# A change to a kernel

A Trainium2 kernel in raw Bass. Each change is traced through the code before it is run; then its result is given, and at the end why.

## The inputs

From the reference program:

~~~python
kernel_name = 'mk_perceiver_d1_seqx_r2_65d88d'
~~~

The reference program's inputs, by name, type and shape:

~~~text
x: float32 [1, 512, 512]
ctx_1024: float32 [1, 8192, 512]
L0_xattn_Wq: float32 [512, 1024]
L0_xattn_bq: float32 [1024]
L0_xattn_Wk: float32 [512, 1024]
L0_xattn_bk: float32 [1024]
L0_xattn_Wv: float32 [512, 1024]
L0_xattn_bv: float32 [1024]
L0_xattn_Wo: float32 [1024, 512]
L0_xattn_bo: float32 [512]
L0_attn_norm1_w: float32 [512]
L0_attn_norm2_w: float32 [512]
L0_attn_in_proj_w: float32 [2048, 512]
L0_attn_conv_w: float32 [1024, 1, 4]
L0_attn_conv_b: float32 [1024]
L0_attn_x_proj_w: float32 [64, 1024]
L0_attn_dt_proj_w: float32 [1024, 32]
L0_attn_dt_proj_b: float32 [1024]
L0_attn_A_log: float32 [1024, 16]
L0_attn_D: float32 [1024]
L0_attn_out_proj_w: float32 [512, 1024]
L0_attn_w1: float32 [2048, 512]
L0_attn_w3: float32 [2048, 512]
L0_attn_w2: float32 [512, 2048]
L0_ffn_router_w: float32 [16, 512]
L0_ffn_gate_up_w: float32 [16, 512, 1024]
L0_ffn_down_w: float32 [16, 512, 512]
L0_ffn_shared_gate_w: float32 [1024, 512]
L0_ffn_shared_up_w: float32 [1024, 512]
L0_ffn_shared_down_w: float32 [512, 1024]
~~~

## The kernel

This version passes the check below. Parts that the changes do not touch are left out, as marked.

~~~python
import math
import numpy as np
import concourse.bass as bass
from concourse import mybir
from contextlib import ExitStack
F32 = mybir.dt.float32
F16 = mybir.dt.float16
ALU = mybir.AluOpType
ACT = mybir.ActivationFunctionType
AX = mybir.AxisListType
P = 128
T = 512
D = 512
TT = T // P
DC = D // P
SA = 16.0
SW = 256.0
class Chain:
    def __init__(self, eng, sem):
        self.eng, self.sem, self.n = eng, sem, 0
# ... lines 21 to 23 left out
    def wait(self):
        self.eng.wait_ge(self.sem, self.n)
# ... lines 26 to 36 left out
    def sb(self, name, shape, dt=F32):
        return self.ctx.enter_context(self.nc.sbuf_tensor(f"{self.prefix}_{name}", shape, dt))
    def ps(self, name, shape, dt=F32):
        return self.ctx.enter_context(self.nc.psum_tensor(f"{self.prefix}_{name}", shape, dt))
    def sem(self, name):
        self.sems.append(self.nc.alloc_semaphore(f"{self.prefix}_{name}"))
        return self.sems[-1]
def identity(nc, pool, tile, made):
    nc.gpsimd.memset(tile[:, :], 0.0).then_inc(made, 1)
    pool.wait_ge(made, 1)
    nc.gpsimd.affine_select(out=tile[:, :], in_=tile[:, :], compare_op=ALU.not_equal, fill=1.0,
                            base=0, pattern=[[-1, P]], channel_multiplier=1).then_inc(made, 1)
NH = 16
DH = 64
S = 8192
CK = 512
NCK = S // CK
# ... lines 54 to 60 stand in the diff
        N = NH * DH
        xs = m.sb("xs", [P, TT, D])
        rows = Rows(m)
        xn = m.sb("xn", [P, TT, D])
        xh, xl = (m.sb(n, [P, DC, T], F16) for n in ("xh", "xl"))
        wf = [m.sb(f"wf{i}", [P, DC, N // 2]) for i in range(3)]
        wh, wl = (m.sb(n, [P, DC, N], F16) for n in ("wh", "wl"))
        bqc, bqs = m.sb("bqc", [P, PAIRS]), m.sb("bqs", [P, PAIRS])
        qf = m.sb("qf", [P, 4, T])
        qh, ql = (m.sb(n, [P, PAIRS, T], F16) for n in ("qh", "ql"))
        ident = m.sb("ident", [P, P])
        xT = m.ps("xT", [P, DC, T])
        qp = m.ps("qp", [P, 4, T])
# ... lines 74 to 85 left out
        def _(sp):
            sp.dma_start(xs[:, :, :], x.rearrange("(t p) d -> p t d", p=P)).then_inc(x_in, 16)
            for n, (w, cols) in enumerate(halves):
                if n >= 3:
                    sp.wait_ge(wl_ready, n - 2)
                src = (wq, wk, wv)[w].rearrange("(c p) n -> p c n", p=P)
                sp.dma_start(wf[n % 3][:, :, :], src[:, :, cols]).then_inc(w_in[n % 3], 16)
                if n == 1:
                    sp.dma_start(bqc[:, :], bq).then_inc(b_in, 16)
            sp.wait_ge(qh_ready, PAIRS)
            sp.dma_start(q_dram[0].rearrange("(j p) t -> p j t", p=P), qh[:, :, :]).then_inc(q_out, 16)
            sp.wait_ge(ql_ready, PAIRS)
            sp.dma_start(q_dram[1].rearrange("(j p) t -> p j t", p=P), ql[:, :, :]).then_inc(q_out, 16)
            sp.wait_ge(q_out, 32)
        @block.gpsimd
        def _(pool):
            identity(nc, pool, ident, made)
            pool.wait_ge(made, 2)
            nc.gpsimd.memset(keep.qz[0][DH:P, :, :], 0.0).then_inc(zero, 1)
            pool.wait_ge(zero, 1)
            nc.gpsimd.memset(keep.qz[1][0:DH, :, :], 0.0).then_inc(zero, 1)
        @block.scalar
        def _(act):
            def split(n):
                w, cols = halves[n]
                act.wait_ge(w_in[n % 3], 16 * (n // 3 + 1))
                nc.scalar.activation(his[w][:, :, cols], wf[n % 3][:, :, :], ACT.Copy, scale=SW).then_inc(wh_ready, 1)
            split(0)
            act.wait_ge(var_ready, 1)
            nc.scalar.activation(rows.sd[:, :], rows.var[:, :], ACT.Sqrt).then_inc(sd_ready, 1)
            split(1)
            for c in range(DC):
                act.wait_ge(xT_ready, c + 1)
                nc.scalar.activation(xh[:, c, :], xT[:, c, :], ACT.Copy, scale=SA).then_inc(xh_ready, 1)
            split(2)
            act.wait_ge(b_ready, 1)
            for j in range(PAIRS):
# ... lines 123 to 128 left out
                for e in range(2):
                    half = slice(e * DH, (e + 1) * DH)
                    nc.scalar.activation(keep.qz[e][half, j, :], qf[half, j % 4, :], ACT.Copy)
                nc.scalar.activation(qh[:, j, :], qf[:, j % 4, :], ACT.Copy).then_inc(qh_ready, 1)
# ... lines 133 to 135 left out
        def _(dve):
# ... lines 137 to 143 left out
            row_factor(nc, dve, own, xs, *rows.all, var_ready, sd_ready, 1, 1e-5, False)
            for t in range(TT):
                nc.vector.tensor_scalar(xn[:, t, :], xs[:, t, :], rows.mv[:, t, 0:1], rows.rs[:, t:t + 1],
# ... lines 147 to 156 left out
            for j in range(PAIRS):
                dve.wait_ge(qh_ready, j + 1)
                nc.vector.tensor_tensor(ql[:, j, :], qf[:, j % 4, :], qh[:, j, :],
# ... lines 160 to 163 left out
        def _(pe):
# ... lines 165 to 170 left out
            for j in range(PAIRS):
                if j >= 4:
                    pe.wait_ge(qf_ready, j - 3)
                cols = slice(j * P, (j + 1) * P)
                product(nc, qp[:, j % 4, :], [p for c in range(DC) for p in
                                              three(wh[:, c, cols], wl[:, c, cols], xh[:, c, :], xl[:, c, :])]
                        ).then_inc(q_ready, 1)
LOG_P_MAX = math.log(256.0)
ONE_K = 256.0
SCORE = 1.0 / (SA * SA * 8)
def context_keys_values(nc, keep, ctxT, bk, kd, vd, m_dram, wpack, wsplit):
    with ExitStack() as ctx:
        m = Space(nc, ctx, "kv")
        cf = [m.sb(f"cf{i}", [P, DC, CK]) for i in range(2)]
        ch, cl = ([m.sb(f"{n}{i}", [P, DC, CK], F16) for i in range(2)] for n in ("ch", "cl"))
        bkc, bks = m.sb("bkc", [P, PAIRS]), m.sb("bks", [P, PAIRS])
# ... lines 187 to 202 stand in the diff
        ch_ready, cl_ready = m.sem("ch_ready"), m.sem("cl_ready")
        k_ready, s1_ready = m.sem("k_ready"), m.sem("s1_ready")
        kf_ready, kl_ready, vl_ready, s1_max = m.sem("kf_ready"), m.sem("kl_ready"), m.sem("vl_ready"), m.sem("s1_max")
        tl_ready, v_ready = m.sem("tl_ready"), m.sem("v_ready")
        kh_ready, vh_ready = m.sem("kh_ready"), m.sem("vh_ready")
        k_out = [m.sem(f"k_out{i}") for i in range(2)]
        v_out = [m.sem(f"v_out{i}") for i in range(2)]
        mr_ready, negm_ready, mt_ready, mrow_ready, m_out = (
            m.sem(n) for n in ("mr_ready", "negm_ready", "mt_ready", "mrow_ready", "m_out"))
        block = ctx.enter_context(nc.Block())
# ... lines 213 to 239 stand in the diff
        def _(pool):
            identity(nc, pool, ident, made)
        @block.scalar
        def _(act):
# ... lines 244 to 252 stand in the diff
                    nc.scalar.activation(kf[:, n % 4, :], kp[:, n % 2, :], ACT.Identity,
                                         bias=bks[:, n:n + 1], scale=1.0 / SW).then_inc(kf_ready, 1)
                    act.wait_ge(kf_ready, PAIRS * g + n + 1 + 2)
                    nc.scalar.activation(ksh[par][:, n, :], kf[:, n % 4, :], ACT.Copy).then_inc(kh_ready, 1)
                    act.wait_ge(v_ready, VT * g + n + 2)
                    kt, half = n // 2, n % 2
                    nc.scalar.activation(
# ... lines 260 to 274 stand in the diff
                    for hd in range(2):
                        act.dma_start(kd[s].rearrange("d (j e) n -> d j e n", e=2)[:, :, hd, bass.ds(g * CK, CK)],
                                      ks[par][hd * DH:(hd + 1) * DH, :, :]).then_inc(k_out[par], 16)
# ... lines 278 to 294 stand in the diff
        def _(dve):
            dve.sem_inc(kf_ready, 2)
# ... lines 297 to 352 stand in the diff
            nc.vector.tensor_scalar(negm[:, :], mr[:, :], -1.0 / ONE_K, LOG_P_MAX / SCORE / ONE_K, ALU.mult,
# ... lines 354 to 371 stand in the diff
                    pe.wait_ge(kf_ready, PAIRS * g + n + 1)
                    cols = slice(n * P, (n + 1) * P)
# ... lines 374 to 395 stand in the diff
RING = 8
LAG = 3
HP = KT // 2
PARTS = (slice(0, P), slice(DH, P), slice(0, P))
NQ = 4
def attention(nc, q_dram, m_dram, kd, vd, o_parts):
    with ExitStack() as ctx:
        m = Space(nc, ctx, "at")
        qh = m.sb("qh", [P, NH * T], F16)
        ql = m.sb("ql", [P, NH * T], F16)
        k_cur = m.sb("k_cur", [P, S], F16)
        k_one = m.sb("k_one", [P, S], F16)
        vs = m.sb("vs", [P, KT, P], F16)
        ones = m.sb("ones", [P, 32], F16)
        pf = m.sb("pf", [P, RING, 2, T])
        ph, pl = (m.sb(n, [P, RING, 2, T], F16) for n in ("ph", "pl"))
        parts = m.sb("parts", [P, 3, T])
        st = m.ps("st", [P, 2, 2, T])
        acc = m.ps("acc", [P, 3, T])
        q_in, const_ready = m.sem("q_in"), m.sem("const_ready")
        k_in = [m.sem(f"k_in{i}") for i in range(NQ)]
        v_in = [m.sem(f"v_in{i}") for i in range(NQ)]
        st_ready, pf_ready, ph_ready, ph_own = (m.sem(n) for n in ("st_ready", "pf_ready", "ph_ready", "ph_own"))
        pl_ready, pv_done, acc_read, o_out = (m.sem(n) for n in ("pl_ready", "pv_done", "acc_read", "o_out"))
        block = ctx.enter_context(nc.Block())
        QP = HP // NQ
        QK = S // NQ
        DVE_HI = 3
# ... lines 424 to 433 stand in the diff
                    sp.dma_start(k[at:at + DH, cols],
                                 kd[s].rearrange("d h n -> d (h n)")[:, bass.ds(n * S + q * QK, QK)]).then_inc(k_in[q], 16)
            def load_values(n, q):
# ... lines 437 to 445 stand in the diff
                    load_keys(h + 1, q)
                    sp.wait_ge(pv_done, h * HP + QP * (q + 1) + RING)
                    load_values(h + 1, q)
            sp.wait_ge(o_out, 48 * NH + 48)
        @block.gpsimd
        def _(pool):
            own = Chain(pool, const_ready)
            own.done(nc.gpsimd.memset(ones[:, :], 1.0))
# ... lines 454 to 468 stand in the diff
                g = h * HP + s
                act.wait_ge(pf_ready, g + 1)
                act.wait_ge(pv_done, g + 1)
                nc.scalar.activation(ph[:, s % RING, :, :], pf[:, s % RING, :, :], ACT.Copy).then_inc(ph_ready, 1)
            def pair(h, s):
                g = h * HP + s
                act.wait_ge(st_ready, g + 1)
                act.wait_ge(pl_ready, g + 1)
                nc.scalar.activation(pf[:, s % RING, :, :], st[:, s % 2, :, :], ACT.Exp,
                                     scale=SCORE).then_inc(pf_ready, 1)
# ... lines 479 to 494 stand in the diff
            dve.sem_inc(pv_done, RING)
            dve.sem_inc(acc_read, 3)
            dve.sem_inc(o_out, 48)
            def pair(h, s):
                g = h * HP + s
                if s % 4 == DVE_HI:
                    dve.wait_ge(pf_ready, g + 1)
                    dve.wait_ge(pv_done, g + 1)
                    nc.vector.tensor_copy(ph[:, s % RING, :, :], pf[:, s % RING, :, :]).then_inc(ph_own, 1)
                    dve.wait_ge(ph_own, h * (HP // 4) + s // 4 + 1)
                else:
# ... lines 506 to 533 stand in the diff
                    pe.wait_ge(pf_ready, g - 1)
                q = bass.ds((h + ahead) * T, T)
                for e in range(2):
                    tile = slice((2 * w + e) * P, (2 * w + e + 1) * P)
                    nc.tensor.matmul(st[:, s % 2, e, :], k_cur[:, tile], qh[:, q], start=True, stop=False)
                    last = nc.tensor.matmul(st[:, s % 2, e, :], k_one[:, tile], ql[:, q], start=False, stop=True)
                last.then_inc(st_ready, 1)
                if s >= LAG:
# ... lines 542 to 548 stand in the diff
    O = (0, 2)
    IN = (2, 4)
    W1 = (6, 4)
    W3 = (10, 4)
    W2 = (14, 4)
    OUT = (18, 2)
    SMALL = (20, 1)
def load_split(eng, wsplit, where, hi, lo, sem):
    at, n = where
    for s, t in enumerate((hi, lo)):
        eng.dma_start(t, wsplit[s][:, at:at + n, :].rearrange("p w n -> p (w n)")).then_inc(sem, 16)
UNSCALE = 1.0 / (SA * SW)
def row_factor(nc, dve, own, src, st, mv, var, sd, rs, tmp, var_ready, sd_ready, n, eps, rms):
    for t in range(TT):
        own.inc(nc.vector.bn_stats(st[:, t, :], src[:, t, :]))
# ... lines 564 to 585 left out
def transpose_rows(nc, src, dst, ident, ready):
    for c in range(DC):
        for t in range(TT):
            last = nc.tensor.transpose(dst[:, c, t * P:(t + 1) * P], src[:, t, c * P:(c + 1) * P], ident[:, :])
        last.then_inc(ready, 1)
def product(nc, out, pairs, start=True, stop=True):
    for n, (a, b) in enumerate(pairs):
        last = nc.tensor.matmul(out, a, b, start=(start and n == 0), stop=(stop and n == len(pairs) - 1))
    return last
def three(ah, al, bh, bl):
    return [(ah, bh), (ah, bl), (al, bh)]
def project_attention(nc, keep, x, o_parts, r_dram, bv, bo, n1w, wsplit):
    with ExitStack() as ctx:
        m = Space(nc, ctx, "pa")
        a0, a1, a2 = (m.sb(f"a{i}", [P, PAIRS, T]) for i in range(3))
        rb = m.sb("rb", [P, PAIRS, T])
        dn = m.sb("dn", [P, 4, DH])
        oh, ol = (m.sb(n, [P, PAIRS, T], F16) for n in ("oh", "ol"))
        woh, wol = (m.sb(n, [P, PAIRS, D], F16) for n in ("woh", "wol"))
        bvc, bvs, nw, nws = (m.sb(n, [P, k]) for n, k in (("bvc", PAIRS), ("bvs", PAIRS), ("nw", DC), ("nws", DC)))
        bob, xs, h = m.sb("bob", [P, D]), m.sb("xs", [P, TT, D]), m.sb("h", [P, TT, D])
        rows = Rows(m)
# ... lines 608 to 617 left out
        def _(sp):
            for e in range(4):
                sp.dma_start(dn[:, e, :], o_parts[2][e * 32].rearrange("(p c) -> p c", p=P)).then_inc(den_in, 16)
            for hd in range(2):
                for n, (dst, rows_) in enumerate(((a0, 0), (a1, DH), (a2, DH))):
                    src = o_parts[n // 2][rows_:rows_ + DH, :].rearrange("p (j e t) -> p j e t", e=2, t=T)
                    sp.dma_start(dst[hd * DH:(hd + 1) * DH, :, :], src[:, :, hd, :]).then_inc(parts_in, 16)
# ... lines 625 to 628 left out
            load_split(sp, wsplit, W.O, woh.rearrange("p j d -> p (j d)"), wol.rearrange("p j d -> p (j d)"), w_in)
# ... lines 630 to 632 left out
            for hd in range(2):
                src = r_dram.rearrange("(j e t) -> j e t", e=2, t=T)[:, hd, :].partition_broadcast(DH)
                sp.dma_start(rb[hd * DH:(hd + 1) * DH, :, :], src).then_inc(rb_in, 16)
# ... lines 636 to 640 left out
        def _(act):
            for j in range(PAIRS):
                act.wait_ge(s_ready, j + 1)
                nc.scalar.activation(oh[:, j, :], a0[:, j, :], ACT.Copy).then_inc(oh_ready, 1)
            for n in range(2):
                act.wait_ge(var_ready, n + 1)
                nc.scalar.activation(rows.sd[:, :], rows.var[:, :], ACT.Sqrt).then_inc(sd_ready, 1)
            act.wait_ge(small_in, 64)
            for c in range(DC):
                act.wait_ge(hT_ready, c + 1)
                nc.scalar.activation(keep.hh[:, c, :], hT[:, c, :], ACT.Copy, scale=nws[:, c:c + 1]).then_inc(hh_ready, 1)
        @block.vector
        def _(dve):
# ... lines 654 to 668 left out
            for j in range(PAIRS):
                nc.vector.tensor_scalar(a0[:, j, :], a0[:, j, :], bvs[:, j:j + 1], None, ALU.add).then_inc(s_ready, 1)
            for j in range(PAIRS):
# ... lines 672 to 678 left out
            row_factor(nc, dve, own, keep.x1, *rows.all, var_ready, sd_ready, 1, 1e-5, False)
            for t in range(TT):
                own.inc(nc.vector.tensor_scalar(keep.a[:, t, :], keep.x1[:, t, :], rows.mv[:, t, 0:1],
                                                rows.rs[:, t:t + 1], ALU.subtract, ALU.mult))
            own.wait()
            row_factor(nc, dve, own, keep.a, *rows.all, var_ready, sd_ready, 2, 1e-6, True)
            for t in range(TT):
                nc.vector.tensor_scalar(h[:, t, :], keep.a[:, t, :], rows.rs[:, t:t + 1], None,
# ... lines 687 to 692 left out
        def _(pe):
            pe.wait_ge(made, 2)
            pe.wait_ge(w_in, 32)
            pe.wait_ge(ol_ready, PAIRS)
            for t in range(TT):
                tok = slice(t * P, (t + 1) * P)
                product(nc, yp[:, t, :], [p for j in range(PAIRS)
# ... lines 700 to 704 left out
DIC = DI // P
DS = 16
DR = 32
def mamba_inputs(nc, keep, convw, convb, dtb, xd_dram, wsplit):
    with ExitStack() as ctx:
        m = Space(nc, ctx, "mi")
        wh, wl = (m.sb(n, [P, DC, 2 * DI], F16) for n in ("wh", "wl"))
        sh, sl = (m.sb(n, [P, WC], F16) for n in ("sh", "sl"))
        xp = m.sb("xp", [P, DIC, T + 3])
        cw, cb, db = m.sb("cw", [P, DIC, 4]), m.sb("cb", [P, DIC]), m.sb("db", [P, DIC])
        xih, xil = (m.sb(n, [P, DIC, T], F16) for n in ("xih", "xil"))
        xd = m.sb("xd", [2 * DS + DR, T])
        dh, dl = (m.sb(n, [DR, T], F16) for n in ("dh", "dl"))
# ... lines 718 to 730 left out
        def _(sp):
            load_split(sp, wsplit, W.IN, wh.rearrange("p c n -> p (c n)"), wl.rearrange("p c n -> p (c n)"), w_in)
# ... lines 733 to 735 left out
            load_split(sp, wsplit, W.SMALL, sh[:, :], sl[:, :], small_in)
# ... lines 737 to 743 left out
        def _(act):
            for f in range(2 * DIC):
                act.wait_ge(p_ready, f + 1)
                if f < DIC:
                    nc.scalar.activation(xp[:, f, 3:], zp[:, f % 4, :], ACT.Copy, scale=UNSCALE).then_inc(p_read, 1)
# ... lines 749 to 752 left out
            for f in range(DIC):
# ... lines 754 to 756 left out
                nc.scalar.activation(xih[:, f, :], keep.xin[:, f, :], ACT.Copy, scale=SA).then_inc(xih_ready, 1)
            act.wait_ge(xd_ready, 1)
            nc.scalar.activation(xd[:, :], xdp[:, :], ACT.Copy, scale=UNSCALE).then_inc(xd_read, 1)
            act.wait_ge(xd_read, 1)
            nc.scalar.activation(dh[:, :], xd[0:DR, :], ACT.Copy, scale=SA).then_inc(dh_ready, 1)
# ... lines 762 to 818 left out
def mamba_scan(nc, keep, a_log, dskip, xd_dram):
    HN = 4
    PASSES = DS // HN
    with ExitStack() as ctx:
# ... lines 823 to 848 left out
        def _(act):
            def high(f):
                act.wait_ge(y_ready, f + 1)
                nc.scalar.activation(keep.yh[:, f, :], y[:, f % 2, :], ACT.Copy, scale=SA).then_inc(yh_ready, 1)
# ... lines 853 to 856 left out
            for i, (f, q) in enumerate(passes):
                if i >= 2:
                    act.wait_ge(scanned, i - 1)
                for n in range(HN):
                    s = q * HN + n
                    last = nc.scalar.activation(da[i % 2][:, n, 1:], keep.delta[:, f, 1:], ACT.Exp,
                                                scale=aneg[:, f, s:s + 1])
                last.then_inc(da_ready, 1)
# ... lines 865 to 868 left out
        def _(dve):
# ... lines 870 to 883 left out
            for i, (f, q) in enumerate(passes):
# ... lines 885 to 905 left out
        def _(pe):
            pe.wait_ge(made, 2)
            for i, (f, q) in enumerate(passes):
# ... lines 909 to 911 left out
                for n in range(HN):
                    last = nc.tensor.matmul(yp[:, f % 2, :], ident[:, :], hs[i % 2][:, n, :],
                                            start=(q == 0 and n == 0), stop=(q == PASSES - 1 and n == HN - 1))
                last.then_inc(summed, 1)
def mamba_output(nc, keep, n2w, wsplit):
    with ExitStack() as ctx:
        m = Space(nc, ctx, "mo")
        wh, wl = (m.sb(n, [P, DIC, D], F16) for n in ("wh", "wl"))
        nw, nws, h = m.sb("nw", [P, DC]), m.sb("nws", [P, DC]), m.sb("h", [P, TT, D])
        rows = Rows(m)
# ... lines 922 to 930 left out
        def _(sp):
            load_split(sp, wsplit, W.OUT, wh.rearrange("p c n -> p (c n)"), wl.rearrange("p c n -> p (c n)"), w_in)
# ... lines 933 to 937 left out
        def _(act):
            act.wait_ge(var_ready, 1)
            nc.scalar.activation(rows.sd[:, :], rows.var[:, :], ACT.Sqrt).then_inc(sd_ready, 1)
            act.wait_ge(nws_ready, 1)
            for c in range(DC):
                act.wait_ge(hT_ready, c + 1)
                nc.scalar.activation(keep.hh[:, c, :], hT[:, c, :], ACT.Copy, scale=nws[:, c:c + 1]).then_inc(hh_ready, 1)
        @block.vector
        def _(dve):
# ... lines 947 to 955 left out
            row_factor(nc, dve, own, keep.a, *rows.all, var_ready, sd_ready, 1, 1e-6, True)
            for t in range(TT):
                nc.vector.tensor_scalar(h[:, t, :], keep.a[:, t, :], rows.rs[:, t:t + 1], None,
# ... lines 959 to 976 left out
def gated_mlp(nc, keep, wsplit):
    with ExitStack() as ctx:
        m = Space(nc, ctx, "gm")
        w1h, w1l, w3h, w3l = (m.sb(n, [P, DC, DF], F16) for n in ("w1h", "w1l", "w3h", "w3l"))
        w2h, w2l = (m.sb(n, [P, DFC, D], F16) for n in ("w2h", "w2l"))
        sg, mf = m.sb("sg", [P, 2, T]), m.sb("mf", [P, 2, T])
        mh, ml = (m.sb(n, [P, DFC, T], F16) for n in ("mh", "ml"))
        rows = Rows(m)
# ... lines 985 to 992 left out
        def _(sp):
            load_split(sp, wsplit, W.W1, w1h.rearrange("p c n -> p (c n)"), w1l.rearrange("p c n -> p (c n)"), w_in)
            load_split(sp, wsplit, W.W3, w3h.rearrange("p c n -> p (c n)"), w3l.rearrange("p c n -> p (c n)"), w_in)
            load_split(sp, wsplit, W.W2, w2h.rearrange("p c n -> p (c n)"), w2l.rearrange("p c n -> p (c n)"), w2_in)
        @block.scalar
        def _(act):
            for f in range(DFC):
# ... lines 1000 to 1003 left out
                if f:
                    act.wait_ge(mf_ready, f)
                    nc.scalar.activation(mh[:, f - 1, :], mf[:, (f - 1) % 2, :], ACT.Copy).then_inc(mh_ready, 1)
            act.wait_ge(mf_ready, DFC)
            nc.scalar.activation(mh[:, DFC - 1, :], mf[:, (DFC - 1) % 2, :], ACT.Copy).then_inc(mh_ready, 1)
            act.wait_ge(var_ready, 1)
            nc.scalar.activation(rows.sd[:, :], rows.var[:, :], ACT.Sqrt).then_inc(sd_ready, 1)
        @block.vector
        def _(dve):
# ... lines 1013 to 1034 left out
            row_factor(nc, dve, own, keep.x1, *rows.all, var_ready, sd_ready, 1, 1e-5, False)
            for t in range(TT):
                own.inc(nc.vector.tensor_scalar(keep.a[:, t, :], keep.x1[:, t, :], rows.mv[:, t, 0:1],
                                                rows.rs[:, t:t + 1], ALU.subtract, ALU.mult))
# ... lines 1039 to 1064 left out
def route(nc, keep, gates, wsplit):
    with ExitStack() as ctx:
        m = Space(nc, ctx, "ro")
        rh, rl = (m.sb(n, [P, DC, NE], F16) for n in ("rh", "rl"))
# ... lines 1069 to 1071 left out
        top, first = m.sb("top", [P, TT]), m.sb("first", [P, TT])
# ... lines 1073 to 1079 left out
        def _(sp):
            at = DIC * 64
            for s, r in enumerate((rh, rl)):
                sp.dma_start(r.rearrange("p c n -> p (c n)"), wsplit[s][:, W.SMALL[0], at:at + DC * NE]).then_inc(w_in, 16)
# ... lines 1084 to 1090 left out
        def _(act):
            for c in range(DC):
                act.wait_ge(hT_ready, c + 1)
                nc.scalar.activation(keep.hh[:, c, :], hT[:, c, :], ACT.Copy, scale=SA).then_inc(hh_ready, 1)
# ... lines 1095 to 1097 left out
        def _(dve):
# ... lines 1099 to 1108 left out
            def pick(src, dst):
                own.done(nc.vector.reduce_max(top[:, :], src[:, :, :], AX.X))
                own.done(nc.vector.tensor_tensor(eq[:, :, :], src[:, :, :], top[:, :].unsqueeze(2).to_broadcast(shape),
                                                 ALU.is_equal))
                own.done(nc.vector.tensor_tensor(eq[:, :, :], eq[:, :, :], rank[:, :, :], ALU.mult))
                own.done(nc.vector.reduce_max(first[:, :], eq[:, :, :], AX.X))
                own.done(nc.vector.tensor_tensor(dst[:, :, :], eq[:, :, :], first[:, :].unsqueeze(2).to_broadcast(shape),
# ... lines 1116 to 1134 left out
def experts(nc, keep, gates, gate_up, down, out):
    with ExitStack() as ctx:
# ... lines 1137 to 1139 left out
        gh, gl = ([m.sb(f"{n}{i}", [P, DC, 2 * EH], F16) for i in range(2)] for n in ("gh", "gl"))
        dh, dl = ([m.sb(f"{n}{i}", [P, EHC, D], F16) for i in range(2)] for n in ("dh", "dl"))
        sg, mf = m.sb("sg", [P, EHC, T]), m.sb("mf", [P, EHC, T])
        mh, ml = ([m.sb(f"{n}{i}", [P, EHC, T], F16) for i in range(2)] for n in ("mh", "ml"))
# ... lines 1144 to 1152 left out
        def _(sp):
            def load(e, par):
                sp.dma_start(gf[par][:, :, :], gate_up.rearrange("(e c p) n -> p e c n", p=P, c=DC)[:, bass.ds(e, 1), :, :]
                             .rearrange("p o c n -> p (o c) n")).then_inc(w_in[par], 16)
                sp.dma_start(df[par][:, :, :], down.rearrange("(e c p) n -> p e c n", p=P, c=EHC)[:, bass.ds(e, 1), :, :]
# ... lines 1158 to 1160 left out
            with sp.Fori(0, NX // 2 - 1) as i:
# ... lines 1162 to 1165 left out
        def loop(eng, body):
            body(0, 0, 0, "first")
            with eng.Fori(0, NX // 2 - 1) as i:
                body(i * 2 + 1, 1, i, "inner")
                body(i * 2 + 2, 0, i + 1, "inner")
            body(NX - 1, 1, NX // 2 - 1, "last")
        @block.scalar
        def _(act):
            def split(e, par, turn):
                act.wait_ge(w_in[par], (turn + 1) * 32)
                nc.scalar.activation(gh[par][:, :, :], gf[par][:, :, :], ACT.Copy, scale=SW).then_inc(wh_ready, 1)
                nc.scalar.activation(dh[par][:, :, :], df[par][:, :, :], ACT.Copy, scale=SW).then_inc(wh_ready, 1)
            def high(e, par, j):
                act.wait_ge(mf_ready, e * EHC + j + 1 + 2)
                nc.scalar.activation(mh[par][:, j, :], mf[:, j, :], ACT.Copy).then_inc(mh_ready, 1)
            def body(e, par, turn, kind):
                for j in range(EHC):
# ... lines 1183 to 1186 left out
                    if j == 2 and kind != "last":
                        if kind != "first":
# ... lines 1189 to 1194 left out
        def _(dve):
            dve.sem_inc(sg_ready, 2)
            dve.sem_inc(mf_ready, 2)
            dve.sem_inc(o_read, TT)
# ... lines 1199 to 1207 left out
            def add(e):
                for t in range(TT):
                    dve.wait_ge(o_ready, e * TT + t + 1)
                    dve.wait_ge(o_read, e * TT + t + 1)
                    nc.vector.scalar_tensor_tensor(keep.x1[:, t, :], op[:, t, :], gates[:, t, bass.ds(e, 1)],
                                                   keep.x1[:, t, :], ALU.mult, ALU.add).then_inc(o_read, 1)
            def body(e, par, turn, kind):
                for j in range(EHC):
                    dve.wait_ge(u_ready, e * EHC + j + 1)
                    dve.wait_ge(sg_ready, e * EHC + j + 1 + 2)
                    dve.wait_ge(ml_ready, e * EHC) if kind != "first" else None
# ... lines 1219 to 1222 left out
                    if j == 2:
                        if kind != "first":
                            add(e - 1)
                        if kind != "last":
# ... lines 1227 to 1232 left out
        def _(pe):
# ... lines 1234 to 1241 left out
            def body(e, par, turn, kind):
                pe.wait_ge(wl_ready, e * 2 + 2)
                for j in range(EHC):
                    for half, bank, free, ready in ((0, gp, sg_ready, g_ready), (1, up, mf_ready, u_ready)):
                        cols = slice(half * EH + j * P, half * EH + (j + 1) * P)
# ... lines 1247 to 1251 left out
                    if j == 1 and kind != "first":
# ... lines 1253 to 1261 left out
def program(nc, x, ctxT, wq, bq, wk, bk, wv, bv, bo, n1w, n2w, convw, convb, dtb, a_log, dskip, wpack, gate_up,
# ... lines 1263 to 1265 left out
    q_dram = scratch("q_dram", [2, NH * DH, T], F16)
    kd = scratch("kd", [2, DH, NH, S], F16)
    vd = scratch("vd", [NH, P, S], F16)
    wsplit = scratch("wsplit", [2, P, WT, WC], F16)
    o_parts = scratch("o_parts", [3, P, NH * T])
    m_dram = scratch("m_dram", [NH * T], F16)
    r_dram = scratch("r_dram", [NH * T])
    xd_dram = scratch("xd_dram", [2 * DS, T])
    with ExitStack() as outer:
        m = Space(nc, outer, "first")
        keep = Keep()
        keep.wkh, keep.wkl, keep.wvh, keep.wvl = (m.sb(n, [P, DC, NH * DH], F16) for n in ("wkh", "wkl", "wvh", "wvl"))
        keep.qz = [m.sb(f"qz{i}", [P, PAIRS, T], F16) for i in range(2)]
        latent_queries(nc, keep, x, wq, bq, wk, wv, q_dram)
        context_keys_values(nc, keep, ctxT, bk, kd, vd, m_dram, wpack, wsplit)
    attention(nc, q_dram, m_dram, kd, vd, o_parts)
    with ExitStack() as outer:
        m = Space(nc, outer, "keep")
        keep = Keep()
        keep.x1, keep.a = m.sb("x1", [P, TT, D]), m.sb("a", [P, TT, D])
        keep.hh, keep.hl = m.sb("hh", [P, DC, T], F16), m.sb("hl", [P, DC, T], F16)
        gates = m.sb("gates", [P, TT, NX])
        project_attention(nc, keep, x, o_parts, r_dram, bv, bo, n1w, wsplit)
        with ExitStack() as inner:
            m = Space(nc, inner, "mamba")
            keep.xin, keep.zs, keep.delta = (m.sb(n, [P, DIC, T]) for n in ("xin", "zs", "delta"))
            keep.yh, keep.yl = (m.sb(n, [P, DIC, T], F16) for n in ("yh", "yl"))
            mamba_inputs(nc, keep, convw, convb, dtb, xd_dram, wsplit)
            mamba_scan(nc, keep, a_log, dskip, xd_dram)
            mamba_output(nc, keep, n2w, wsplit)
# ... lines 1296 to 1300 left out
def layout(inputs):
# ... lines 1302 to 1305 left out
    def rows(w):
# ... lines 1307 to 1317 left out
    out = dict(
# ... lines 1319 to 1322 left out
        wpack=packed.reshape(P, WT, WC).transpose(1, 0, 2), gate_up=gate_up, down=down)
# ... lines 1324 to 1335 left out
~~~

## The check

Each version is built for the chip and then run in the instruction-level simulator with its race detector on. The run must end, and the outputs must be finite and agree with the reference within bounds. A version can fail by a data race, a semaphore race, a deadlock, NaN or inf, wrong values, a read of memory that it has not written, or a refusal by the build. The simulator fills memory that was never written with NaN and refuses most reads of bytes that still belong to an earlier tile. The race detector takes semaphore waits and drains, with what follows from them, as order. Queue order serves between TensorE's matmuls and transposes, except in the row-tile case below; on another engine it does not order a compute instruction's write after an earlier compute instruction's read, whatever the distance. It also counts as data races, when nothing orders them, two engines on one PSUM bank and 32-partition quadrant, reads included; two matmuls from different row tiles of one tiling mode into one bank and quadrant; and two Pool instructions in which different Q7 cores both read or both write the same 16 partitions, the cores being counted from each operand's start partition. A wait on an engine's compute instruction covers its earlier compute instructions. Most reads of SBUF or PSUM bytes last written under another tensor's name are refused, padding included.

## Change 1, to the kernel above

~~~diff
--- before.py
+++ after.py
@@ -54,7 +54,8 @@
 PAIRS = NH // 2
 KT = S // P
 WC = 2048
-WT = 2 * (NCK - 2)
+TW = 3
+WT = TW * (NCK // 2 - 1)
 def latent_queries(nc, keep, x, wq, bq, wk, wv, q_dram):
     with ExitStack() as ctx:
         m = Space(nc, ctx, "lq")
@@ -187,16 +188,16 @@
         kf = m.sb("kf", [P, 4, CK])
         ksh, ksl = ([m.sb(f"{n}{i}", [P, PAIRS, CK], F16) for i in range(2)] for n in ("ksh", "ksl"))
         vs = [m.sb(f"vs{i}", [P, NH, CK // P, 2 * DH], F16) for i in range(2)]
-        tf = [m.sb(f"tf{i}", [P, WC]) for i in range(2)]
-        th, tl = ([m.sb(f"{n}{i}", [P, WC], F16) for i in range(2)] for n in ("th", "tl"))
+        tf = [m.sb(f"tf{i}", [P, WC]) for i in range(TW)]
+        th, tl = ([m.sb(f"{n}{i}", [P, WC], F16) for i in range(TW)] for n in ("th", "tl"))
         mx = m.sb("mx", [P, NCK * NH * TT])
         mr, negm = m.sb("mr", [P, NH * TT]), m.sb("negm", [P, NH * TT])
         mrow = m.sb("mrow", [NH * TT, P], F16)
         ident = m.sb("ident", [P, P])
         kp, vp = m.ps("kp", [P, 2, CK]), m.ps("vp", [P, 2, CK])
         s1 = m.ps("s1", [P, 4, CK])
-        t_in = [m.sem(f"t_in{i}") for i in range(2)]
-        t_out = [m.sem(f"t_out{i}") for i in range(2)]
+        t_in = [m.sem(f"t_in{i}") for i in range(TW)]
+        t_out = [m.sem(f"t_out{i}") for i in range(TW)]
         th_ready = m.sem("th_ready")
         b_in, b_ready, made = m.sem("b_in"), m.sem("b_ready"), m.sem("made")
         c_in = [m.sem(f"c_in{i}") for i in range(2)]
@@ -213,27 +214,33 @@
         VT = 2 * (CK // P)
         MG = 4
         ctx_v = ctxT.rearrange("(c p) s -> p c s", p=P)
+        def chunks(eng, chunk):
+            chunk(0, 0, 0, None, {})
+            with eng.Fori(0, NCK // 2 - 1) as i:
+                for odd in (1, 0):
+                    chunk(i * 2 + (2 - odd), odd, i + (1 - odd), i, {3: 0, 7: 1} if odd else {5: 2})
+            chunk(NCK - 1, 1, NCK // 2 - 1, None, {})
         @block.sync
         def _(sp):
             for n in range(2):
                 sp.dma_start(cf[n][:, :, :], ctx_v[:, :, n * CK:(n + 1) * CK]).then_inc(c_in[n], 16)
             sp.dma_start(bkc[:, :], bk).then_inc(b_in, 16)
-            def chunk(g, par, at):
-                sp.wait_ge(tl_ready, 2 * g + 2)
-                for e in range(2):
-                    sp.dma_start(tf[e][:, :], wpack[bass.ds(g * 2 + e, 1), :, :]
-                                 .rearrange("o p n -> (o p) n")).then_inc(t_in[e], 16)
-                sp.wait_ge(ch_ready, g + 1)
-                sp.wait_ge(cl_ready, g + 1)
-                sp.dma_start(cf[par][:, :, :], ctx_v[:, :, bass.ds(at + 2 * CK, CK)]).then_inc(c_in[par], 16)
             with sp.Fori(0, NCK // 2 - 1) as i:
-                for par in range(2):
-                    chunk(i * 2 + par, par, i * (2 * CK) + par * CK)
+                for odd in (1, 0):
+                    sp.wait_ge(ch_ready, i * 2 + (2 - odd))
+                    sp.wait_ge(cl_ready, i * 2 + (2 - odd))
+                    sp.dma_start(cf[1 - odd][:, :, :],
+                                 ctx_v[:, :, bass.ds(i * (2 * CK) + (3 - odd) * CK, CK)]).then_inc(c_in[1 - odd], 16)
+                    for e in ((0, 1) if odd else (2,)):
+                        sp.wait_ge(tl_ready, i * TW + e + 1)
+                        sp.dma_start(tf[e][:, :], wpack[bass.ds(i * TW + e, 1), :, :]
+                                     .rearrange("o p n -> (o p) n")).then_inc(t_in[e], 16)
             sp.wait_ge(mrow_ready, 1)
             sp.dma_start(m_dram.rearrange("(r p) -> r p", p=P), mrow[:, :]).then_inc(m_out, 16)
             sp.wait_ge(m_out, 16)
+            for e in range(TW):
+                sp.wait_ge(t_out[e], 32 * (NCK // 2))
             for par in range(2):
-                sp.wait_ge(t_out[par], 32 * (NCK - 1))
                 sp.wait_ge(k_out[par], 64 * (NCK // 2 + 1))
                 sp.wait_ge(v_out[par], 16 * (NCK // 2 + 1))
         @block.gpsimd
@@ -244,9 +251,9 @@
             act.wait_ge(c_in[0], 16)
             nc.scalar.activation(ch[0][:, :, :], cf[0][:, :, :], ACT.Copy, scale=SA).then_inc(ch_ready, 1)
             act.wait_ge(b_ready, 1)
-            def chunk(g, par, i, more, weights):
-                act.wait_ge(k_out[par], 64 * (i + 1))
-                act.wait_ge(v_out[par], 16 * (i + 1))
+            def chunk(g, par, uses, i, tiles):
+                act.wait_ge(k_out[par], 64 * (uses + 1))
+                act.wait_ge(v_out[par], 16 * (uses + 1))
                 for n in range(8):
                     act.wait_ge(k_ready, PAIRS * g + n + 1)
                     act.wait_ge(kl_ready, PAIRS * g + n + 1)
@@ -260,15 +267,15 @@
                         vs[par][:, half * 8:(half + 1) * 8, kt, 0:DH],
                         vp[:, n % 2, :].rearrange("p (h d) -> p h d", d=DH), ACT.Copy,
                         scale=1.0 / SW).then_inc(vh_ready, 1)
-                    if more and n == 1:
+                    if n == 1 and (i is not None or g == 0):
                         nxt = 1 - par
-                        act.wait_ge(c_in[nxt], 16 * (i + 1) + 16 * par)
+                        act.wait_ge(c_in[nxt], 16 * (uses + 1) + 16 * par)
                         nc.scalar.activation(ch[nxt][:, :, :], cf[nxt][:, :, :], ACT.Copy,
                                              scale=SA).then_inc(ch_ready, 1)
-                    if weights and n % 4 == 3:
-                        e = n // 4
-                        act.wait_ge(t_in[e], 16 * (g + 1))
-                        act.wait_ge(t_out[e], 32 * (g + 1))
+                    if n in tiles:
+                        e = tiles[n]
+                        act.wait_ge(t_in[e], 16 * (i + 1))
+                        act.wait_ge(t_out[e], 32 * (i + 1))
                         nc.scalar.activation(th[e][:, :], tf[e][:, :], ACT.Copy, scale=SW).then_inc(th_ready, 1)
                 act.wait_ge(kl_ready, PAIRS * (g + 1) + 4)
                 for s, ks in enumerate((ksh, ksl)):
@@ -278,17 +285,12 @@
                 act.wait_ge(vl_ready, VT * (g + 1) + 2)
                 act.dma_start(vd.rearrange("h p s -> p h s")[:, :, bass.ds(g * CK, CK)],
                               vs[par].rearrange("p h t c -> p h (t c)")).then_inc(v_out[par], 16)
-                if weights:
-                    act.wait_ge(tl_ready, 2 * g + 4)
-                    for e in range(2):
-                        for s, t in enumerate((th, tl)):
-                            act.dma_start(wsplit[s].rearrange("p w n -> p (w n)")[:, bass.ds(g * (2 * WC) + e * WC, WC)],
-                                          t[e][:, :]).then_inc(t_out[e], 16)
-            with act.Fori(0, NCK // 2 - 1) as i:
-                for par in range(2):
-                    chunk(i * 2 + par, par, i, True, True)
-            for par in range(2):
-                chunk(NCK - 2 + par, par, NCK // 2 - 1, par == 0, False)
+                for e in tiles.values():
+                    act.wait_ge(tl_ready, i * TW + e + 1 + TW)
+                    for s, t in enumerate((th, tl)):
+                        act.dma_start(wsplit[s].rearrange("p w n -> p (w n)")[:, bass.ds(i * (TW * WC) + e * WC, WC)],
+                                      t[e][:, :]).then_inc(t_out[e], 16)
+            chunks(act, chunk)
             act.wait_ge(mt_ready, 1)
             nc.scalar.activation(mrow[:, :], kp[0:NH * TT, 0, 0:P], ACT.Copy).then_inc(mrow_ready, 1)
         @block.vector
@@ -297,56 +299,52 @@
             dve.sem_inc(kl_ready, 4)
             dve.sem_inc(vl_ready, 2)
             dve.sem_inc(s1_max, 2)
-            dve.sem_inc(tl_ready, 2)
+            dve.sem_inc(tl_ready, TW)
             dve.sem_inc(v_ready, 1)
             for par in range(2):
                 dve.sem_inc(k_out[par], 64)
                 dve.sem_inc(v_out[par], 16)
-                dve.sem_inc(t_out[par], 32)
+            for e in range(TW):
+                dve.sem_inc(t_out[e], 32)
             dve.wait_ge(b_in, 16)
             nc.vector.tensor_scalar(bks[:, :], bkc[:, :], SA, None, ALU.mult).then_inc(b_ready, 1)
             dve.wait_ge(ch_ready, 1)
             nc.vector.scalar_tensor_tensor(cl[0][:, :, :], cf[0][:, :, :], SA, ch[0][:, :, :],
                                            ALU.mult, ALU.subtract).then_inc(cl_ready, 1)
-            def maxima(g, n, first):
-                for q in (first, first + 1):
-                    dve.wait_ge(s1_ready, g * (PAIRS * MG) + n * MG + q + 1)
-                    at = (2 * n + q // 2) * TT + (q % 2) * 2
+            def maxima(g, n, groups):
+                if n == 0 and isinstance(g, int) and g == 0:
+                    return
+                for q in groups:
+                    dve.wait_ge(s1_ready, g * (PAIRS * MG) + (n - 1) * MG + q + 1)
+                    at = 2 * (n - 1) * TT + q * 2
                     nc.vector.reduce_max(mx[:, bass.ds(g * (NH * TT) + at, 2)], s1[:, (q % 2) * 2:(q % 2) * 2 + 2, :],
                                          AX.X).then_inc(s1_max, 1)
-            def chunk(g, par, i, more, weights):
+            def chunk(g, par, uses, i, tiles):
                 for n in range(8):
-                    if n:
-                        maxima(g, n - 1, 0)
+                    maxima(g, n, (0, 1))
                     dve.wait_ge(kh_ready, PAIRS * g + n + 1)
                     nc.vector.tensor_tensor(ksl[par][:, n, :], kf[:, n % 4, :], ksh[par][:, n, :],
                                             ALU.subtract).then_inc(kl_ready, 1)
-                    if n:
-                        maxima(g, n - 1, 2)
+                    maxima(g, n, (2, 3))
                     dve.wait_ge(vh_ready, VT * g + n + 1)
                     kt, half = n // 2, n % 2
                     hs = slice(half * 8, (half + 1) * 8)
                     nc.vector.scalar_tensor_tensor(
                         vs[par][:, hs, kt, DH:2 * DH], vp[:, n % 2, :].rearrange("p (h d) -> p h d", d=DH),
                         1.0 / SW, vs[par][:, hs, kt, 0:DH], ALU.mult, ALU.subtract).then_inc(vl_ready, 1)
-                    if more and n == 1:
+                    if n == 1 and (i is not None or g == 0):
                         dve.wait_ge(ch_ready, g + 2)
                         nxt = 1 - par
                         nc.vector.scalar_tensor_tensor(cl[nxt][:, :, :], cf[nxt][:, :, :], SA,
                                                        ch[nxt][:, :, :], ALU.mult,
                                                        ALU.subtract).then_inc(cl_ready, 1)
-                    if weights and n % 4 == 3:
-                        e = n // 4
-                        dve.wait_ge(th_ready, 2 * g + e + 1)
+                    if n in tiles:
+                        e = tiles[n]
+                        dve.wait_ge(th_ready, i * TW + e + 1)
                         nc.vector.scalar_tensor_tensor(tl[e][:, :], tf[e][:, :], SW, th[e][:, :], ALU.mult,
                                                        ALU.subtract).then_inc(tl_ready, 1)
-                maxima(g, 7, 0)
-                maxima(g, 7, 2)
-            with dve.Fori(0, NCK // 2 - 1) as i:
-                for par in range(2):
-                    chunk(i * 2 + par, par, i, True, True)
-            for par in range(2):
-                chunk(NCK - 2 + par, par, NCK // 2 - 1, par == 0, False)
+            chunks(dve, chunk)
+            maxima(NCK, 0, range(MG))
             dve.wait_ge(s1_max, NCK * PAIRS * MG + 2)
             nc.vector.reduce_max(mr[:, :], mx.rearrange("p (c n) -> p n c", c=NCK), AX.X).then_inc(mr_ready, 1)
             dve.wait_ge(mr_ready, 1)
@@ -354,18 +352,18 @@
                                     ALU.add).then_inc(negm_ready, 1)
         @block.tensor
         def _(pe):
-            def scores(g, n, par, groups):
-                if n < 0:
+            def scores(g, par, n, q):
+                if n == 0 and isinstance(g, int) and g == 0:
                     return
-                pe.wait_ge(kh_ready, PAIRS * g + n + 1)
-                for q in groups:
-                    pe.wait_ge(s1_max, g * (PAIRS * MG) + n * MG + q + 1)
-                    for e in range(2):
-                        t = (q % 2) * 2 + e
-                        last = nc.tensor.matmul(s1[:, t, :], keep.qz[q // 2][:, n, t * P:(t + 1) * P],
-                                                ksh[par][:, n, :], start=True, stop=True)
-                    last.then_inc(s1_ready, 1)
-            def chunk(g, par):
+                j, keys = (n - 1) % PAIRS, ksh[par if n else 1 - par]
+                pe.wait_ge(kh_ready, PAIRS * g + n)
+                pe.wait_ge(s1_max, g * (PAIRS * MG) + (n - 1) * MG + q + 1)
+                for e in range(2):
+                    t = (q % 2) * 2 + e
+                    last = nc.tensor.matmul(s1[:, t, :], keep.qz[q // 2][:, j, t * P:(t + 1) * P],
+                                            keys[:, j, :], start=True, stop=True)
+                last.then_inc(s1_ready, 1)
+            def chunk(g, par, uses, i, tiles):
                 pe.wait_ge(ch_ready, g + 1)
                 pe.wait_ge(cl_ready, g + 1)
                 for n in range(8):
@@ -374,22 +372,21 @@
                     pairs = [p for c in range(DC) for p in three(keep.wkh[:, c, cols], keep.wkl[:, c, cols],
                                                                  ch[par][:, c, :], cl[par][:, c, :])]
                     product(nc, kp[:, n % 2, :], pairs[:6], stop=False)
-                    scores(g, n - 1, par, (0,))
+                    scores(g, par, n, 0)
                     product(nc, kp[:, n % 2, :], pairs[6:], start=False).then_inc(k_ready, 1)
-                    scores(g, n - 1, par, (1,))
+                    scores(g, par, n, 1)
                     pe.wait_ge(vl_ready, VT * g + n + 1)
                     kt, half = n // 2, n % 2
                     tok, cols = slice(kt * P, (kt + 1) * P), slice(half * 512, (half + 1) * 512)
                     pairs = [p for c in range(DC) for p in three(ch[par][:, c, tok], cl[par][:, c, tok],
                                                                  keep.wvh[:, c, cols], keep.wvl[:, c, cols])]
                     product(nc, vp[:, n % 2, :], pairs[:6], stop=False)
-                    scores(g, n - 1, par, (2,))
+                    scores(g, par, n, 2)
                     product(nc, vp[:, n % 2, :], pairs[6:], start=False).then_inc(v_ready, 1)
-                    scores(g, n - 1, par, (3,))
-                scores(g, 7, par, range(MG))
-            with pe.Fori(0, NCK // 2) as i:
-                for par in range(2):
-                    chunk(i * 2 + par, par)
+                    scores(g, par, n, 3)
+            chunks(pe, chunk)
+            for q in range(MG):
+                scores(NCK, 0, 0, q)
             pe.wait_ge(made, 2)
             pe.wait_ge(negm_ready, 1)
             nc.tensor.transpose(kp[0:NH * TT, 0, 0:P], negm[:, :], ident[:, :]).then_inc(mt_ready, 1)
@@ -424,10 +421,10 @@
         @block.sync
         def _(sp):
             src = q_dram.rearrange("s (h d) t -> s d h t", d=DH)
-            for q, s, at in ((qh, 0, 0), (ql, 1, 0), (qh, 0, DH)):
-                sp.dma_start(q[at:at + DH, :].rearrange("d (h t) -> d h t", t=T), src[s]).then_inc(q_in, 16)
-            sp.wait_ge(const_ready, 4)
-            sp.dma_start(ql[DH:DH + 1, :], m_dram.rearrange("(o n) -> o n", o=1)).then_inc(q_in, 16)
+            def load_queries(first, end):
+                for q, s, at in ((qh, 0, 0), (ql, 1, 0), (qh, 0, DH)):
+                    sp.dma_start(q[at:at + DH, first * T:end * T].rearrange("d (h t) -> d h t", t=T),
+                                 src[s][:, first:end, :]).then_inc(q_in, 16)
             def load_keys(n, q):
                 cols = slice(q * QK, (q + 1) * QK)
                 for k, s, at in ((k_cur, 0, 0), (k_cur, 1, DH), (k_one, 0, 0)):
@@ -437,9 +434,14 @@
                 sp.dma_start(vs[:, q * 2 * QP:(q + 1) * 2 * QP, :].rearrange("p k c -> p (k c)"),
                              vd.rearrange("h p s -> p h s")[:, bass.ds(n, 1), q * QK:(q + 1) * QK]
                              .rearrange("p h s -> p (h s)")).then_inc(v_in[q], 16)
+            load_queries(0, 1)
             for q in range(NQ):
                 load_keys(0, q)
+                if q == 0:
+                    sp.wait_ge(const_ready, 2)
+                    sp.dma_start(ql[DH:DH + 1, :], m_dram.rearrange("(o n) -> o n", o=1)).then_inc(q_in, 16)
                 load_values(0, q)
+            load_queries(1, NH)
             with sp.Fori(0, NH - 1) as h:
                 for q in range(NQ):
                     sp.wait_ge(st_ready, h * HP + QP * (q + 1))
@@ -454,15 +456,18 @@
             own.done(nc.gpsimd.memset(ql[DH:P, :], 0.0))
             own.done(nc.gpsimd.memset(k_one[DH:P, :], 0.0))
             own.done(nc.gpsimd.memset(k_one[DH:DH + 1, :], ONE_K))
-        def turns(eng, pair, end):
+        def turns(eng, pair, end=None, when=None):
             for s in range(LAG):
                 pair(0, s)
             with eng.Fori(0, NH - 1) as h:
                 for s in range(LAG, HP + LAG):
+                    if end and s == HP + when:
+                        end(h)
                     pair(h, s)
-                end(h)
             for s in range(LAG, HP):
                 pair(NH - 1, s)
+            if end:
+                end(NH - 1)
         @block.scalar
         def _(act):
             def hi(h, s):
@@ -479,16 +484,11 @@
                 if s and (s - 1) % 4 != DVE_HI:
                     hi(h, s - 1)
             def end(h):
-                act.wait_ge(pv_done, h * HP + HP + RING)
-                act.wait_ge(o_out, h * 48 + 48)
-                for n, rows in enumerate(PARTS):
-                    nc.scalar.activation(parts[rows, n, :], acc[rows, n, :], ACT.Copy).then_inc(acc_read, 1)
                 act.wait_ge(acc_read, h * 3 + 6)
                 for n, rows in enumerate(PARTS):
                     act.dma_start(o_parts[n][rows, bass.ds(h * T, T)],
                                   parts[rows, n, :]).then_inc(o_out, 16)
-            turns(act, pair, end)
-            end(NH - 1)
+            turns(act, pair, end, LAG - 1)
         @block.vector
         def _(dve):
             dve.sem_inc(pl_ready, RING)
@@ -506,28 +506,39 @@
                     dve.wait_ge(ph_ready, h * (HP // 4 * 3) + s // 4 * 3 + s % 4 + 1)
                 nc.vector.tensor_tensor(pl[:, s % RING, :, :], pf[:, s % RING, :, :], ph[:, s % RING, :, :],
                                         ALU.subtract).then_inc(pl_ready, 1)
-            turns(dve, pair, lambda h: None)
+            def end(h):
+                dve.wait_ge(pv_done, h * HP + HP + RING)
+                dve.wait_ge(o_out, h * 48 + 48)
+                for n, rows in enumerate(PARTS):
+                    nc.vector.tensor_copy(parts[rows, n, :], acc[rows, n, :]).then_inc(acc_read, 1)
+            turns(dve, pair, end, LAG - 2)
         @block.tensor
         def _(pe):
             def values(h, s):
                 if s % QP == 0:
                     pe.wait_ge(v_in[s // QP], 16 * (h + 1))
-                if s == 0:
-                    pe.wait_ge(acc_read, h * 3 + 3)
                 pe.wait_ge(pl_ready, h * HP + s + 1 + RING)
                 first, final = s == 0, s == HP - 1
                 r = s % RING
+                if first:
+                    pe.wait_ge(acc_read, h * 3 + 1)
                 nc.tensor.matmul(acc[:, 0, :], vs[:, 2 * s, :], ph[:, r, 0, :], start=first, stop=False)
-                nc.tensor.matmul(acc[0:DH, 0, :], vs[:, 2 * s, 0:DH], pl[:, r, 0, :], start=False, stop=False)
+                nc.tensor.matmul(acc[:, 0, :], vs[:, 2 * s + 1, :], ph[:, r, 1, :], start=False, stop=False)
+                if first:
+                    pe.wait_ge(acc_read, h * 3 + 2)
+                nc.tensor.matmul(acc[0:DH, 0, :], vs[:, 2 * s, 0:DH], pl[:, r, 0, :], start=False, stop=final)
                 nc.tensor.matmul(acc[DH:P, 1, :], vs[:, 2 * s + 1, 0:DH], pl[:, r, 1, :], start=first, stop=final)
+                if first:
+                    pe.wait_ge(acc_read, h * 3 + 3)
                 for e, (p, half) in enumerate((p, half) for p in (ph, pl) for half in range(2)):
-                    nc.tensor.matmul(acc[e * 32:(e + 1) * 32, 2, :], ones[:, :], p[:, r, half, :],
-                                     start=first, stop=final, tile_position=(0, e * 32))
-                nc.tensor.matmul(acc[:, 0, :], vs[:, 2 * s + 1, :], ph[:, r, 1, :], start=False,
-                                 stop=final).then_inc(pv_done, 1)
+                    last = nc.tensor.matmul(acc[e * 32:(e + 1) * 32, 2, :], ones[:, :], p[:, r, half, :],
+                                            start=first, stop=final, tile_position=(0, e * 32))
+                last.then_inc(pv_done, 1)
             def pair(h, s):
                 ahead, w = divmod(s, HP)
                 g = h * HP + s
+                if ahead and w == 0:
+                    pe.wait_ge(q_in, 112)
                 if w % QP == 0:
                     pe.wait_ge(k_in[w // QP], 48 * (h + ahead + 1))
                 if not isinstance(g, int) or g >= 2:
@@ -542,7 +553,7 @@
                     values(h, s - LAG)
             pe.wait_ge(q_in, 64)
             pe.wait_ge(const_ready, 4)
-            turns(pe, pair, lambda h: None)
+            turns(pe, pair)
             for s in range(HP - LAG, HP):
                 values(NH - 1, s)
 class W:
~~~

### Trace

1. Hunks in order.
 - Constants: `TW = 3`, `WT = TW * (NCK // 2 - 1)` = 21; before, 2*14 = 28.
 - kv buffers: `tf`, `th`, `tl`, `t_in`, `t_out` go from two to three.
 - `chunks` peels chunk 0 and chunk 15; the loop runs odd then even chunks.
 - SP: context loads and weight loads are reordered.
 - ACT, DVE: tile indices come from `tiles`; `maxima` lags across chunks.
 - PE: `scores` for pair 7 moves into the next chunk's n = 0.
 - Attention SP: the queries split into head 0 and the rest; `m_dram` row waits `const_ready` 2.
 - `turns`: `end` moves inside the next head's steps; the accumulator copy moves from ACT to DVE.
 - PE `values`: order of matmuls and `acc_read` waits change; `pv_done` sits on the last denominator matmul.

2. Does WT = 21 agree with the W table? `SMALL = (20, 1)` ends at 21, so 21 tiles suffice. Loop: i = 0..6, three tiles each, 21. `layout` reshapes with WT; its packing is left out, but 21 tiles of W are all it must hold.

3. Space in kv, bytes per partition. Outer: wkh, wkl, wvh, wvl 4*8192 = 32768; qz 2*8192 = 16384; 49152. cf 2*8192 = 16384; ch, cl 4*4096 = 16384; kf 8192; ksh, ksl 4*8192 = 32768; vs 2*(16*4*128*2 = 16384) = 32768; tf 3*8192 = 24576; th, tl 6*4096 = 24576; mx 16*64*4 = 4096; mr, negm 512; mrow 256; ident 512; bkc, bks 64. Sum: 49152+16384+16384+8192+32768+32768 = 155648; +49152 = 204800; +4096+512+256+512+64 = 210240. The SBUF page gives 224 KiB active less 16 KiB scratch, about 208 KiB = 212992. Margin about 2,600 bytes. Space closes, barring unseen allocations in left-out lines; the printed kernel with the diff hunks shows the whole list between lines 182 and 202.

4. Chunk indices. Odd: `i*2+1`, par 1, uses i. Even: `i*2+2`, par 0, uses i+1. Last: 15, par 1, uses 7. Buffer uses: par 0 chunk 0 uses 0, chunk 2 uses 1; par 1 chunk 1 uses 0. `k_out[par]` wait 64*(uses+1) with 64 seeded; each use adds 4*16. Good. Final SP waits 64*9 and 16*9: eight uses plus the seed. Good.

5. Context loads. SP loads cf 0 and 1 at the start. odd = 1: waits `ch_ready` i*2+1, i.e. chunk 2i split, loads chunk 2i+2 into cf[0] at i*1024+2*512. odd = 0: waits 2i+2, loads 2i+3 into cf[1]. At i = 6: chunks 14, 15. ACT in chunk g converts chunk g+1: par 0 waits c_in[1] 16*(uses+1): chunk 0 -> 16; chunk 2 (uses 1) -> 32, second load of cf[1]. Par 1, chunk 1: c_in[0] 16*(0+1)+16 = 32, second load. Good. Last chunk has i None and g = 15: no conversion. DVE uses `ch_ready` g+2. Good. ch[nxt] overwritten in chunk g at n = 1 was read by PE in chunk g-1: ACT waited `v_ready` VT*g+n+2, seed 1, so v_ready n=1 of chunk g done, covering all earlier PE matmuls. DVE's cl[nxt] waits `ch_ready`, after that ACT wait, so transitively ordered; DVE's previous cl reads of cf[nxt] gate SP via cl_ready.

6. Weight tiles. SP order per i: cf[0], tiles 0, 1, cf[1], tile 2. Waits `tl_ready` i*3+e+1, seed 3: i=0 1,2,3 pass. i=1: 4 means real tile 0 done, i.e. tf[0] free of DVE; th of it read by DVE after ACT, so ACT's read of tf[0] is done too. ACT: odd chunk n=3 tile 0, n=7 tile 1; even n=5 tile 2. `t_in[e]` 16*(i+1) per slot. `th_ready` i*3+e+1 in order 0,1,2. `t_out[e]` 32*(i+1), seed 32, two stores per turn: closes th/tl reuse. DVE's write of tl waits th_ready, after ACT's t_out wait. Store waits `tl_ready` i*3+e+1+3. Final 32*8 = seed + 7*32. Deadlock: SP tile 0 of turn i needs DVE tile 0 of turn i-1, finished. cf[1] for 2i+3 is needed in chunk 2i+2 at n=1; SP reaches it after issuing tiles 0, 1 for turn i, which wait only on turn i-1. SP's wait for ch_ready 2i+2 is met in chunk 2i+1 at n=1. Tiles 0 and 1 at turn i are issued after ch_ready 2i+1, met in chunk 2i. No cycle.

7. Scores across chunks. At n = 0 of chunk g, `(n-1) % 8` = 7, keys `ksh[1 - par]`, `kh_ready` PAIRS*g = pair 7 of chunk g-1. `s1_max` g*32-4+q+1, seed 2: group index continues g*32-4..-1. Good. Is ksh[1-par] overwritten before it is read? ACT in chunk g+1 writes ksh[1-par][0] after `k_ready` PAIRS*(g+1)+1, a PE increment after chunk g's n = 0 scores. For pair 7, later still. Good. `k_out` covers DMA reads. With n=0 of chunk 0 skipped: g is the int 0 there. After the loop `scores(NCK, 0, 0, q)`: keys ksh[1], waits kh_ready 128, j 7. Good.

8. Maxima. n = 0: `at` = -2*4 + q*2 plus g*64: columns g*64-8+2q, i.e. previous chunk's pair 7. Old column (2n+q//2)*4+(q%2)*2 = 8n+2q, q=2: 8n+4. Equal. With a Fori g ≥ 1, g*64-8 ≥ 56. `mx` all 1024 columns written. Can PE and DVE deadlock at n=0? PE: product half, scores q0 (needs s1_max -2 groups), k_ready, scores q1, then `vl_ready` VT*g+n+1, seed 2: needs one before the last. DVE at chunk g n=0: maxima (0,1) need PE scores 0, 1, issued before PE's vl wait; then kh_ready, ksl; then maxima (2,3): group 2 needs PE past the vl wait, which at step n needs real vl n-1 steps, already done. Group 3 is issued after v product; DVE waits for it before vl n. PE score 3 needs s1_max group 1. No cycle. ACT's `kl_ready` PAIRS*(g+1)+4 at chunk end: DVE supplies it at n=7 before maxima (2,3). `vl_ready` end also supplied by DVE.

9. Is `act.wait_ge(kl_ready ...)` for `kf` intact? Unchanged. After the end, `kp` transpose waits `negm_ready`, which follows all of ACT's reads through s1_max... kp[.,0] last read by ACT at n=6 of chunk 15; `kh_ready` 128 waited by PE covers it. Good. mrow conversion: |negm| legality unchanged.

10. Attention loads. q_in: load_queries(0,1) 48, m row 16 → 64; load_queries(1,16) 48 → 112. Is the wait 64 a race? The second group's increments could fill the 64 before the first four loads finish. `load_queries(1, NH)` is issued on SP with no wait between it and the first four: SP's only wait in between is `const_ready`. The DMA page says two DMAs in flight sharing one semaphore can meet a count before the earlier one has landed. PE's `wait_ge(q_in, 64)` can then be met by increments of the later three loads while an earlier one is missing: 48 + 16 from any four of seven DMAs.

11. Does anything else order them? `load_keys` and `load_values` sit between, but on `k_in` and `v_in`, without a wait. SP waits `const_ready` 2 only, on Pool. Completion is not FIFO per issuing engine. So wait 64 can be met by different increments; head 0's `qh`, `ql` or the bias row could be unread-ready. PE's next wait `q_in` 112 comes only at head 1.

12. `const_ready` 2: Pool `Chain.done` order is ones, ql, k_one, k_one row; 2 covers the ql memset, so the m row is ordered. ql[0:DH] load is disjoint from rows 64..127. PE waits `const_ready` 4. Good.

13. `turns`: DVE end at s == HP+1, ACT at HP+2. DVE end(h) waits pv_done h*32+40, the last value step; PE issues values(h, 31) at its s = 34, after st for w = 2.

14. At s = 33, DVE waits before its own pair(h, 33). PE s = 34 needs pl of step 31, done, and `pf_ready` g-1 = step 32 exp; ACT pair 33 needs pf steps, with pl_ready g+1 seeded 8. No DVE step 33 needed by PE for values 31. KT = 64, HP = 32 confirmed. PE next-head value 0 at s = 3 waits acc_read h*3+1.., seed 3 and in order of DVE copies. Bank 0 pair first, then bank 1 and bank 2: banks match copy 1, 2, 3. Bank 0's `start` clears on its first matmul, and `stop=final` now sits on the DH-wide matmul.

15. Verdict: the kv and accumulator rework trace clean. The riskiest new place is the shared `q_in`: seven loads in flight, PE waiting for 64 out of 112. That is independent of schedule as a detectable ambiguity, so a semaphore race is forecast.

Verdict before the run: it fails with a semaphore race (chance of passing: 8 in 100).

### Result

The version failed with a semaphore race.

~~~text
SemaphoreRace: PE (I-4310) waits for semaphore $100 at_q_in >= 64, which can be met by SP (I-3450) (incremented it to 16), SP (I-3451) (incremented it to 32), SP (I-3452) (incremented it to 48), SP (I-3457) (incremented it to 64) and also by SP (I-3457) (incremented it to 64), SP (I-3471) (incremented it to 80), SP (I-3472) (incremented it to 96), SP (I-3473) (incremented it to 112): on hardware the wait may pass after either.
~~~

## Why change 1 failed

Another version passed the same check. Against the failing version (the hunks that bear on the fault; one other is left out):

~~~diff
--- before.py
+++ after.py
@@ -409,7 +409,7 @@
         parts = m.sb("parts", [P, 3, T])
         st = m.ps("st", [P, 2, 2, T])
         acc = m.ps("acc", [P, 3, T])
-        q_in, const_ready = m.sem("q_in"), m.sem("const_ready")
+        q_in, q_rest_in, const_ready = m.sem("q_in"), m.sem("q_rest_in"), m.sem("const_ready")
         k_in = [m.sem(f"k_in{i}") for i in range(NQ)]
         v_in = [m.sem(f"v_in{i}") for i in range(NQ)]
         st_ready, pf_ready, ph_ready, ph_own = (m.sem(n) for n in ("st_ready", "pf_ready", "ph_ready", "ph_own"))
@@ -421,10 +421,10 @@
         @block.sync
         def _(sp):
             src = q_dram.rearrange("s (h d) t -> s d h t", d=DH)
-            def load_queries(first, end):
+            def load_queries(first, end, sem):
                 for q, s, at in ((qh, 0, 0), (ql, 1, 0), (qh, 0, DH)):
                     sp.dma_start(q[at:at + DH, first * T:end * T].rearrange("d (h t) -> d h t", t=T),
-                                 src[s][:, first:end, :]).then_inc(q_in, 16)
+                                 src[s][:, first:end, :]).then_inc(sem, 16)
             def load_keys(n, q):
                 cols = slice(q * QK, (q + 1) * QK)
                 for k, s, at in ((k_cur, 0, 0), (k_cur, 1, DH), (k_one, 0, 0)):
@@ -434,14 +434,14 @@
                 sp.dma_start(vs[:, q * 2 * QP:(q + 1) * 2 * QP, :].rearrange("p k c -> p (k c)"),
                              vd.rearrange("h p s -> p h s")[:, bass.ds(n, 1), q * QK:(q + 1) * QK]
                              .rearrange("p h s -> p (h s)")).then_inc(v_in[q], 16)
-            load_queries(0, 1)
+            load_queries(0, 1, q_in)
             for q in range(NQ):
                 load_keys(0, q)
                 if q == 0:
                     sp.wait_ge(const_ready, 2)
                     sp.dma_start(ql[DH:DH + 1, :], m_dram.rearrange("(o n) -> o n", o=1)).then_inc(q_in, 16)
                 load_values(0, q)
-            load_queries(1, NH)
+            load_queries(1, NH, q_rest_in)
             with sp.Fori(0, NH - 1) as h:
                 for q in range(NQ):
                     sp.wait_ge(st_ready, h * HP + QP * (q + 1))
@@ -538,7 +538,7 @@
                 ahead, w = divmod(s, HP)
                 g = h * HP + s
                 if ahead and w == 0:
-                    pe.wait_ge(q_in, 112)
+                    pe.wait_ge(q_rest_in, 48)
                 if w % QP == 0:
                     pe.wait_ge(k_in[w // QP], 48 * (h + ahead + 1))
                 if not isinstance(g, int) or g >= 2:
~~~

In the failing version seven loads on SP share `q_in`. `load_queries(0, 1)` issues three, the `m_dram` row into `ql[DH:DH + 1, :]` is the fourth, and `load_queries(1, NH)` issues three more. No SP wait stands between the fourth and the last three.

PE runs `pe.wait_ge(q_in, 64)` before head 0. The sum 64 is reached by I-3450, I-3451, I-3452 and I-3457, and equally by I-3457 with I-3471, I-3472 and I-3473. In the second case head 0's `qh` and `ql` blocks need not have landed. The message reports exactly these two sets.

The deciding rule is on the DMA page and in the message: completion is not FIFO per issuing engine, and loads in flight on one semaphore can fill each other's count. The original passing kernel put only four loads on `q_in`, so 64 was the full total and needed every one.

The repair adds `q_rest_in`, passes it through `load_queries(1, NH, q_rest_in)`, and waits `pe.wait_ge(q_rest_in, 48)` at head 1. Each wait now equals its semaphore's total, 4*16 and 3*16, so this cures the fault.

A chip is exposed too: the page records stale reads on trn2 from a shared semaphore. Stale queries in this kernel: not run.

The trace in hindsight. The forecast was right. Steps 10 and 11 decided it: seven loads, a wait of 64 out of 112, and no wait after the fourth load.

Step 6 is false in "is met in chunk 2i+1 at n=1": `ch_ready` reaches 2i+2 when chunk 2i+1 is converted, in chunk 2i at n = 1. Its "`ch_ready` 2i+1, met in chunk 2i" is false too: that is chunk 2i-1, or the prologue for i = 0. Both come earlier, so its no-cycle finding stands.

Step 10 is false in "SP's only wait in between is `const_ready`": that wait precedes the fourth load.

Step 12's order of the `own.done` calls is printed, but the body of `Chain.done` is left out; step 2 left `layout` unseen. The result settles the `q_in` doubt.

To carry over. When a change splits a DMA load and adds later loads on the same semaphore, compare each wait with the total of all increments that can be in flight by then. A wait below that total needs its own semaphore, or the later loads ordered after that wait or after the loads that it counts.
